# A change to a kernel

A Trainium2 kernel in raw Bass. Each change is traced through the code before it is run; then its result is given, and at the end why.

## The inputs

From the reference program:

~~~python
kernel_name = 'mk_adaln_d2_jaxref_r8_3db664'
~~~

The reference program's inputs, by name, type and shape:

~~~text
L0_attn_x: float32 [32, 256, 128]
L0_attn_Wq: float32 [128, 128]
L0_attn_Wk: float32 [32, 128]
L0_attn_Wv: float32 [32, 128]
L0_attn_Wo: float32 [128, 128]
L0_attn_E: float32 [255, 8]
L0_ffn_Wg: float32 [16, 128]
L0_ffn_W1: float32 [16, 128, 128]
L0_ffn_b1: float32 [16, 128]
L0_ffn_W2: float32 [16, 128, 128]
L0_ffn_b2: float32 [16, 128]
L0_ffn_W3: float32 [16, 128, 128]
L0_ffn_b3: float32 [16, 128]
L0_c: float32 [32, 128]
L0_wmod: float32 [128, 768]
L1_attn_W_in: float32 [512, 128]
L1_attn_conv_w: float32 [256, 1, 4]
L1_attn_conv_b: float32 [256]
L1_attn_W_x: float32 [40, 256]
L1_attn_W_dt: float32 [256, 8]
L1_attn_b_dt: float32 [256]
L1_attn_A_log: float32 [256, 16]
L1_attn_D_param: float32 [256]
L1_attn_W_out: float32 [128, 256]
L1_ffn_weight: float32 [128, 128]
L1_ffn_aux_weight1: float32 [128, 128]
L1_ffn_aux_weight2: float32 [128, 128]
L1_ffn_bias: float32 [128]
L1_c: float32 [32, 128]
L1_wmod: float32 [128, 768]
~~~

## The kernel

This version passes the check below. Parts that the changes do not touch are left out, as marked.

~~~python
from contextlib import ExitStack
import concourse.bass as bass
from concourse import mybir
F32 = mybir.dt.float32
BF16 = mybir.dt.bfloat16
I32 = mybir.dt.int32
ALU = mybir.AluOpType
ACT = mybir.ActivationFunctionType
AX_X = mybir.AxisListType.X
P = 128
B, T, D = 32, 256, 128
PAIRS = B // 2
TOK = 2 * T
TILES = TOK // P
EPS = 1e-5
H, G, HD = 16, 4, 8
QB = 8
NB = T // QB
KROWS = G * HD
QROWS = KROWS + QB * HD
MAX_POS = 128
CHUNKS = 2 * NB // 2
GROUPS = 4
CPG = CHUNKS // GROUPS
BPG = 2 * CPG
PIECES = 4
NE, NG, TOPK, TOPG, ROUTE_SCALE = 16, 4, 4, 2, 2.5
DI, NH, NS, DTR, KC = 256, 2, 16, 8, 4
# ... lines 29 to 35 stand in the diff
IN_SHAPES = [
    ("x", (PAIRS, TOK, D)), ("wq_rep", (P, H * QROWS)), ("wk_t", (P, KROWS)), ("wv_t", (P, P)),
# ... lines 38 to 50 stand in the diff
        def sb(name, shape, dt=F32):
            return ctx.enter_context(nc.sbuf_tensor(name, shape, dt))
        def sem(name):
            s = ctx.enter_context(nc.semaphore(name))
            sems.append(s)
            return s
        bank = [ctx.enter_context(nc.psum_tensor(f"bank{k}", [P, 512], F32)) for k in range(8)]
# ... lines 58 to 63 left out
        w3_t = sb("w3_t", [P, NE, P])
        w2_t = sb("w2_t", [P, NE, P])
        b1_c = sb("b1_c", [P, NE])
        b3_c = sb("b3_c", [P, NE])
        b2_r = sb("b2_r", [SROWS, D])
# ... lines 69 to 78 stand in the diff
        ffn_b = sb("ffn_b", [P, 1])
        ident = sb("ident", [P, P])
        mask_q = sb("mask_q", [QROWS, G, QB])
# ... lines 82 to 88 stand in the diff
        x_a = sb("x_a", [P, TILES, D])
        x_res = sb("x_res", [P, TILES, D])
        st_a = sb("st_a", [P, TILES, 6])
        mv_a = sb("mv_a", [P, TILES, 2])
# ... lines 93 to 136 left out
        few = sb("few", [P, TILES])
        gmax = sb("gmax", [P, TILES, NG])
        beats = sb("beats", [P, TILES, NG, NG])
        ties = sb("ties", [P, TILES, NG, NG])
# ... lines 141 to 151 stand in the diff
        th = [cut(2048 + k * 512, 512) for k in range(2)]
        zh = [cut(5120 + k * 512, 512) for k in range(2)]
        uh = [cut(3072 + k * 512, 512) for k in range(2)]
        w_rest = h_f[:, :]
        w_rows = ao_raw[:, :]
        CONV = 512
        acc = cut(CONV, 1024).rearrange("p (h t) -> p h t", h=NH)
        act_t = cut(CONV + 1024, 1024).rearrange("p (h t) -> p h t", h=NH)
        act_z = cut(CONV + 2048, 1024).rearrange("p (h t) -> p h t", h=NH)
        gz_t = cut(CONV + 3072, 1024).rearrange("p (h t) -> p h t", h=NH)
        sp_e = acc
# ... lines 163 to 174 stand in the diff
        g0 = sem("g0")
        s_silu = sem("s_silu")
        s_mod = sem("s_mod")
        s_modv = sem("s_modv")
        s_nega = sem("s_nega")
        s_dtx = sem("s_dtx")
        s_m1 = sem("s_m1")
        s_m1c = sem("s_m1c")
        s_wc = sem("s_wc")
# ... lines 184 to 187 left out
        wx_dt = y_b[0:DTR, 0:DI]
        wdt_t = y_b[0:DTR, DI:2 * DI]
        sgn = y_a[:, 0:B]
        def flat(t):
            n = len(t.shape)
            return t[:, :] if n == 2 else t[:, :, :].rearrange("p a b -> p (a b)")
        loads = [("wq_rep", flat(wq_rep)), ("wk_t", flat(wk_t)), ("wv_t", flat(wv_t)), ("wo_x", flat(wo_x)),
                 ("e_shift", ke[KROWS:QROWS, :, :].rearrange("p a b -> p (a b)")), ("wg_t", flat(wg_t)),
                 ("w1_t", flat(w1_t)), ("w3_t", flat(w3_t)), ("w2_t", flat(w2_t)), ("b1_c", flat(b1_c)),
                 ("b3_c", flat(b3_c)), ("b2_r", flat(b2_r)), ("c_t", c_t), ("wmod", wmod), ("win_t", flat(win_t)),
                 ("conv_w", flat(conv_w)), ("conv_b", flat(conv_b)), ("wx_bc", flat(wx_bc)), ("wx_dt", wx_dt),
# ... lines 199 to 207 stand in the diff
        def x_pair(p):
            return dram["x"][p].rearrange("(t q) d -> q t d", q=P)
        with nc.Block() as block:
            @block.sync
            def _(sp):
                for name, dst in loads:
                    sp.dma_start(dst, dram[name]).then_inc(loaded, 16)
# ... lines 215 to 220 left out
            def _(pe):
# ... lines 222 to 230 left out
                nc.tensor.matmul(bank[3][:, 0:D], ffn_a1, ffn_w_t, start=True, stop=True).then_inc(s_m1, 1)
                pe.wait_ge(s_m1c, 1)
                nc.tensor.matmul(bank[4][:, 0:D], ffn_m1, ffn_a2, start=True, stop=True).then_inc(s_wc, 1)
            @block.scalar
            def _(act):
                act.wait_ge(loaded, LOADED)
                nc.scalar.activation(c_silu, c_t, ACT.Silu).then_inc(s_silu, 1)
                nc.scalar.activation(neg_a[:, :], neg_a[:, :], ACT.Exp).then_inc(s_nega, 1)
# ... lines 239 to 242 left out
                nc.scalar.activation(ffn_m1, bank[3][:, 0:D], ACT.Copy).then_inc(s_m1c, 1)
# ... lines 244 to 246 left out
            def _(dve):
# ... lines 248 to 254 left out
                for m in range(12):
# ... lines 256 to 260 left out
                    else:
                        nc.vector.tensor_scalar(sgn, src, 0.0, 2.0, ALU.is_ge, ALU.mult).then_inc(s_modv, 1)
                        nc.vector.tensor_scalar(mod[:, m, :], src, -1.0, None, ALU.mult).then_inc(s_modv, 1)
# ... lines 264 to 269 left out
                        nc.vector.scalar_tensor_tensor(mod[:, m, :], sgn, -1.0, mod[:, m, :], ALU.add, ALU.mult).then_inc(s_modv, 1)
                        n += 1
                        dve.wait_ge(s_modv, n)
        xa_in, xr_in = sem("xa_in"), sem("xr_in")
        ke_in = [sem(f"ke_in{q}") for q in range(PIECES)]
        a_st, a_mv, a_sd, a_rstd, a_xn, a_tr, a_h = (sem("a_" + n) for n in ("st", "mv", "sd", "rstd", "xn", "tr", "h"))
        b_st, b_mv, b_sd, b_rstd, b_xn, b_tr, b_h = (sem("b_" + n) for n in ("st", "mv", "sd", "rstd", "xn", "tr", "h"))
        a_k, a_kc, a_v, a_vc, a_q, a_qm = (sem("a_" + n) for n in ("k", "kc", "v", "vc", "q", "qm"))
        a_s, a_max, a_exp, a_t, a_tc, a_pv, a_ao, a_inv, a_dg, a_r, a_on = (
            sem("a_" + n) for n in ("s", "max", "exp", "t", "tc", "pv", "ao", "inv", "dg", "r", "on"))
        a_wo, a_y, a_back, a_res = (sem("a_" + n) for n in ("wo", "y", "back", "res"))
        m_logit, m_exp, m_ch, m_wt, m_cp, m_rest, m_mid, m_parts = (
# ... lines 282 to 292 stand in the diff
            sem(n) for n in ("s_hl", "s_yl", "f_o", "f_y", "f_back", "f_x3", "f_m", "f_t", "f_g", "f_x", "o_out"))
        f_st, f_mv, f_sd, f_rstd, f_xn, f_tr, f_h = (sem("f_" + n) for n in ("st", "mv", "sd", "rstd", "xn", "tr", "h"))
        numbers = sorted(s.num for s in sems)
        assert numbers == list(range(numbers[0], numbers[0] + len(sems)))
        def clear_semaphores():
            with nc.Block() as block:
                @block.sync
                def _(sp):
                    sp.sem_clear(range(numbers[0], numbers[-1] + 1))
# ... lines 302 to 314 left out
        def tile(ap, t):
            return ap[:, t * P:(t + 1) * P]
# ... lines 317 to 330 left out
        def ln_root_gpsimd(pool, L):
            v, y, t, n = L["sd"][:, :], L["rstd"][:, :], L["nw"][:, :], 2
            pool.wait_ge(L["s_mv"], 1)
            nc.gpsimd.tensor_scalar(v, L["mv"][:, :, 1], EPS, None, ALU.add).then_inc(L["s_nw"], 1)
            pool.wait_ge(L["s_nw"], 1)
            nc.gpsimd.tensor_scalar(y.bitcast(I32), v.bitcast(I32), -0.5, float(ROOT_SEED), ALU.mult, ALU.add).then_inc(L["s_nw"], 1)
            for k in range(ROOT_STEPS):
                pool.wait_ge(L["s_nw"], n)
                nc.gpsimd.tensor_tensor(t, v, y, ALU.mult).then_inc(L["s_nw"], 1)
                pool.wait_ge(L["s_nw"], n + 1)
                nc.gpsimd.tensor_tensor(t, t, y, ALU.mult).then_inc(L["s_nw"], 1)
                pool.wait_ge(L["s_nw"], n + 2)
                nc.gpsimd.tensor_scalar(t, t, -0.5, 1.5, ALU.mult, ALU.add).then_inc(L["s_nw"], 1)
                pool.wait_ge(L["s_nw"], n + 3)
                nc.gpsimd.tensor_tensor(y, y, t, ALU.mult).then_inc(L["s_rstd"] if k == ROOT_STEPS - 1 else L["s_nw"], 1)
# ... lines 346 to 357 left out
        def ln_out_scalar(act, L, p, shift, scale, src):
            act.wait_ge(L["s_tr"], 1)
            for b in range(2):
                last = nc.scalar.activation(half(L["h"], b), half(src, b), ACT.Identity, bias=scale_of(shift, p, b),
                                            scale=scale_of(scale, p, b))
            last.then_inc(L["s_h"], 1)
# ... lines 364 to 371 left out
        def tokens(ap):
            return ap.rearrange("p (t d) -> p t d", t=TILES)
        def a_keys_tensor(pe, with_b):
            pe.wait_ge(a_h, 1)
# ... lines 376 to 382 stand in the diff
        def a_keys_scalar(act, after_scores):
            act.wait_ge(a_k, 1)
            if after_scores:
                for q in range(PIECES):
                    act.wait_ge(ke_in[q], 16)
            nc.scalar.activation(k_t[:, :], bank[7][0:KROWS, :], ACT.Copy).then_inc(a_kc, 1)
        def a_values_in_scalar(act):
            act.wait_ge(a_v, 1)
            nc.scalar.activation(v_s[:, :, :], tokens(bank[7])[:, :, 0:KROWS], ACT.Copy).then_inc(a_vc, 1)
        def a_spread_sync(sp, b, q):
            n = NB // PIECES
            sp.dma_start(ke[0:KROWS, q * n:(q + 1) * n, :],
                         half(k_t, b).unsqueeze(1).broadcast_to([KROWS, n, T])).then_inc(ke_in[q], 16)
# ... lines 396 to 402 left out
        def a_query_tensor(pe, u, after_scores):
            b, h = unit(u)
            if u == 0:
                pe.wait_ge(a_kc, 1)
# ... lines 407 to 410 left out
            elif after_scores:
                pe.wait_ge(a_on, GROUPS)
# ... lines 413 to 415 left out
        def a_query_vector(dve, u):
# ... lines 417 to 419 left out
            nc.vector.tensor_tensor(q_st[:, NB * b:NB * (b + 1), h:h + 2, :],
                                    query_bank(u)[0:QROWS, :].rearrange("p (h i a) -> p i h a", h=2, a=QB), m, ALU.mult).then_inc(a_qm, 1)
# ... lines 422 to 426 left out
        def a_chunk_tensor(pe, c, after_f):
            if c < CHUNKS:
# ... lines 429 to 431 left out
                if c >= 2:
                    pe.wait_ge(a_exp, c - 1)
# ... lines 434 to 442 left out
            if g is not None:
                pe.wait_ge(a_dg, g + 1)
                pe.wait_ge(a_ao, g + 1)
# ... lines 446 to 448 left out
            if 0 <= c < CHUNKS:
                pe.wait_ge(a_exp, c + 1)
                if c:
                    pe.wait_ge(a_tc, c)
                elif after_f:
                    pe.wait_ge(s_g, 1)
# ... lines 455 to 459 left out
        def a_values_tensor(pe, g, after_f):
# ... lines 461 to 471 left out
            last.then_inc(a_pv, 1)
# ... lines 473 to 477 left out
        def a_chunk_vector(dve, c):
            g = group_at(c, VALUES)
            if g is not None:
                dve.wait_ge(a_exp, CPG * (g + 1))
# ... lines 482 to 486 left out
                nc.vector.tensor_tensor(dg[:, :, :], rinv[:, cols].unsqueeze(2).broadcast_to([P, BPG, G * QB]),
                                        mask_d[:, :].unsqueeze(1).broadcast_to([P, BPG, G * QB]), ALU.mult).then_inc(a_dg, 1)
            g = group_at(c, SCALED)
            if g is not None:
                dve.wait_ge(a_r, g + 1)
                cols = slice(BPG * g, BPG * (g + 1))
                nc.vector.tensor_tensor(ao[:, cols, :, :].rearrange("p i g a -> p (i g a)"), ao_raw[:, :], inverse_bank(g)[:, :],
                                        ALU.mult).then_inc(a_on, 1)
        def a_chunk_scalar(act, c, after_f):
            k = c - 2
            if 0 <= k < CHUNKS:
# ... lines 498 to 504 stand in the diff
                                     bank[2][:, :].rearrange("p (k c) -> p k c", k=2), ACT.Copy).then_inc(a_tc, 1)
            if c < CHUNKS:
                act.wait_ge(a_max, c + 1)
# ... lines 508 to 513 left out
                last.then_inc(a_exp, 1)
            g = group_at(c, VALUES)
            if g is not None:
                act.wait_ge(a_pv, g + 1)
                if g:
                    act.wait_ge(a_on, g)
                nc.scalar.activation(ao_raw[:, :], bank[3][:, :], ACT.Copy).then_inc(a_ao, 1)
        def a_end_tensor(pe, with_next):
            pe.wait_ge(a_on, GROUPS)
# ... lines 523 to 534 left out
        def a_end_vector(dve, with_b):
# ... lines 536 to 539 left out
            nc.vector.tensor_tensor(x1[:, :, :], x_res[:, :, :], tokens(bank[7]), ALU.add).then_inc(a_res, 1)
# ... lines 541 to 545 left out
        def m_logits_scalar(act):
            act.wait_ge(m_logit, 1)
            nc.scalar.activation(gate[:, :, :], tokens(bank[7])[:, :, 0:NE], ACT.Exp, scale=-1.0).then_inc(m_exp, 1)
# ... lines 549 to 553 left out
        def split_first_scalar(act, src, keep, parts, ready, s_cp):
            act.wait_ge(ready, 1)
            last = nc.scalar.activation(parts[:, :], src[0:SROWS, :], ACT.Copy)
            if keep is not None:
                last = nc.scalar.activation(keep[0:SROWS, :], src[0:SROWS, :], ACT.Copy)
            last.then_inc(s_cp, 1)
        def split_first_vector(dve, src, parts, rest, s_cp, s_rest):
            dve.wait_ge(s_cp, 1)
            nc.vector.tensor_tensor(rest[0:SROWS, :], src[0:SROWS, :], parts[:, :], ALU.subtract).then_inc(s_rest, 1)
        def split_next_scalar(act, parts, rest, s_rest, s_mid):
            act.wait_ge(s_rest, 1)
            for k in range(1, PARTS):
                last = nc.scalar.activation(parts[32 * k:32 * k + 32, :], rest[32 * k:32 * k + 32, :], ACT.Copy)
            last.then_inc(s_mid, 1)
        def split_last_vector(dve, parts, rest, s_mid, s_done):
            dve.wait_ge(s_mid, 1)
            nc.vector.tensor_tensor(parts[64:96, :], rest[64:96, :], parts[64:96, :], ALU.subtract).then_inc(s_done, 1)
# ... lines 571 to 668 left out
        def m_expert_vector(dve, e):
# ... lines 670 to 673 left out
            nc.vector.tensor_tensor(zh[e % 2], zh[e % 2], uh[e % 2], ALU.mult).then_inc(m_b, 1)
            dve.wait_ge(m_wb, e + 1)
            dve.wait_ge(m_b, e + 1)
            nc.vector.tensor_tensor(zh[e % 2], zh[e % 2], bank[6][:, :], ALU.mult).then_inc(m_hh, 1)
        def m_end_scalar(act, p):
            act.wait_ge(m_w2, NE)
# ... lines 680 to 683 left out
        def m_end_vector(dve, after_f):
# ... lines 685 to 687 left out
            nc.vector.tensor_tensor(x_b[:, :, :], x1[:, :, :], tokens(bank[4]), ALU.add).then_inc(b_x, 1)
            dve.wait_ge(b_x, 1)
            ln_stats_vector(dve, LN_S, x_b)
        def s_in_tensor(pe, part):
            pe.wait_ge(n_h, 1)
            for k in (0, 1) if part == 0 else (2, 3):
                nc.tensor.matmul(bank[4 + k][:, :], win_t[:, k * P:(k + 1) * P], h_b[:, :], start=True, stop=True).then_inc(s_xz, 1)
        def s_z_scalar(act, h):
            act.wait_ge(s_xz, NH + h + 1)
            nc.scalar.activation(gz_t[:, h, :], bank[6 + h][:, :], ACT.Tanh, scale=0.5).then_inc(s_z, 1)
        def s_conv_vector(dve, h, part):
            a, x = (ap.rearrange("p (b t) -> p b t", b=2) for ap in (acc[:, h, :], bank[4 + h][:, :]))
            if part == 0:
                dve.wait_ge(s_xz, h + 1)
                nc.vector.tensor_scalar(a, x, conv_w[:, h, KC - 1:KC], None, ALU.mult).then_inc(s_cv, 1)
            for back in (1,) if part == 0 else range(2, KC):
                dve.wait_ge(s_cv, KC * h + back)
                nc.vector.scalar_tensor_tensor(a[:, :, back:], x[:, :, 0:T - back], conv_w[:, h, KC - 1 - back:KC - back],
                                               a[:, :, back:], ALU.mult, ALU.add).then_inc(s_cv, 1)
        def s_conv_scalar(act, h):
            act.wait_ge(s_cv, KC * (h + 1))
            nc.scalar.activation(act_t[:, h, :], acc[:, h, :], ACT.Tanh, bias=conv_b[:, h:h + 1], scale=0.5).then_inc(s_ct, 1)
        def s_half_vector(dve, h):
            dve.wait_ge(s_cv, KC * (h + 1))
            nc.vector.tensor_scalar(act_z[:, h, :], acc[:, h, :], 0.5, conv_b[:, h:h + 1], ALU.mult, ALU.add).then_inc(s_cz, 1)
        def s_gate_vector(dve, h):
            dve.wait_ge(s_cz, h + 1)
            dve.wait_ge(s_ct, h + 1)
            nc.vector.scalar_tensor_tensor(x_conv[:, h, :], act_t[:, h, :], 1.0, act_z[:, h, :], ALU.add, ALU.mult).then_inc(s_xc, 1)
        def s_zgate_vector(dve, h):
            dve.wait_ge(s_z, h + 1)
            nc.vector.scalar_tensor_tensor(z_gate[:, h, :], gz_t[:, h, :], 1.0, bank[6 + h][:, :], ALU.add, ALU.mult).then_inc(s_zg, 1)
        def s_step_tensor(pe, h):
            if h == 0:
                pe.wait_ge(s_xc, NH)
                pe.wait_ge(s_zg, 1)
            for k in range(NH):
                last = nc.tensor.matmul(bank[5 + h][:, :], w_dtx[:, k, h * P:(h + 1) * P], x_conv[:, k, :],
                                        start=(k == 0), stop=(k == NH - 1))
            last.then_inc(s_dtp, 1)
        def s_rows_tensor(pe, with_next):
# ... lines 729 to 736 stand in the diff
        def s_relu_vector(dve, h):
            if h == 0:
                dve.wait_ge(s_zg, NH)
            dve.wait_ge(s_sp1, h + 1)
            nc.vector.tensor_scalar(sp_r[:, h, :], bank[5 + h][:, :], b_dt[:, h:h + 1], 0.0, ALU.add, ALU.max).then_inc(s_spr, 1)
        def s_exp_scalar(act):
            act.wait_ge(s_sp1, NH)
            nc.scalar.activation(sp_e[:, :, :], sp_e[:, :, :], ACT.Exp, scale=-1.0).then_inc(s_sp2, 1)
# ... lines 745 to 747 left out
        def s_step_vector(dve, k):
            if k == 0:
                dve.wait_ge(s_sp2, 1)
                nc.vector.tensor_scalar(sp_u[:, :, :], sp_e[:, :, :], 1.0, None, ALU.add).then_inc(s_spv, 1)
# ... lines 752 to 755 left out
            elif k == 2:
                dve.wait_ge(s_spv, 2)
                dve.wait_ge(s_spr, NH)
                nc.vector.tensor_tensor(sp_r[:, :, :], sp_r[:, :, :], sp_u[:, :, :], ALU.subtract).then_inc(s_spv, 1)
            else:
                dve.wait_ge(s_spv, 3)
                dve.wait_ge(s_sp3, 1)
# ... lines 763 to 860 stand in the diff
                                           ALU.mult, ALU.add).then_inc(s_yv, 1)
        def f_out_tensor(pe):
            pe.wait_ge(s_yv, NH)
            for k in range(NH):
                last = nc.tensor.matmul(bank[3][:, :], wout_t[:, k, :], z_gate[:, k, :], start=(k == 0), stop=(k == NH - 1))
# ... lines 866 to 872 left out
        def f_res_vector(dve):
            dve.wait_ge(f_back, 1)
            nc.vector.tensor_tensor(x_b[:, :, :], x_b[:, :, :], tokens(bank[3]), ALU.add).then_inc(f_x3, 1)
# ... lines 876 to 891 left out
        def f_end_vector(dve):
            dve.wait_ge(f_back, 2)
            nc.vector.tensor_tensor(x_b[:, :, :], x_b[:, :, :], tokens(bank[3]), ALU.add).then_inc(f_x, 1)
# ... lines 895 to 900 left out
            return slot - PREP0 + FEW
        def exp_of(slot):
            if slot < PREP0:
# ... lines 904 to 911 stand in the diff
                f_res_tensor(pe)
            elif slot == 10:
                ln_tensor(pe, LN_F, bank[3])
# ... lines 915 to 925 left out
        def projection_vector(dve, slot, p):
# ... lines 927 to 931 left out
                ln_norm_vector(dve, LN_F, x_b)
            elif slot == 12:
                f_gate_vector(dve, p)
# ... lines 935 to 942 stand in the diff
                m_down_tensor(pe, NE - 1)
            if k == AT["back"]:
                m_back_tensor(pe)
            if k == AT["turned"]:
# ... lines 947 to 951 left out
            if k == AT["dt0"]:
                s_step_tensor(pe, 0)
            if k == AT["dt1"]:
# ... lines 955 to 963 stand in the diff
            if k == AT["turned"]:
                ln_out_scalar(act, LN_S, p, 6 + SA, 6 + CA, bank[4])
            for h in range(NH):
                if k == AT["tanh_z"] + 2 * h:
# ... lines 968 to 970 left out
                if k == AT["step"] + h:
                    s_step_scalar(act, h)
            if k == AT["exp"]:
# ... lines 974 to 985 stand in the diff
            if k == AT["norm"]:
                ln_norm_vector(dve, LN_S, x_b)
            for h in range(NH):
                if k == AT["conv"] + 2 * h:
# ... lines 990 to 995 left out
                    s_zgate_vector(dve, h)
                if k == AT["step"] + h:
                    s_relu_vector(dve, h)
# ... lines 999 to 1008 stand in the diff
                    pe.wait_ge(s_cv, NH * KC)
                ln_tensor(pe, LN_A, bank[4])
            if k == AT["keys"]:
                a_keys_tensor(pe, with_b)
# ... lines 1013 to 1017 left out
        def next_vector(dve, k):
# ... lines 1019 to 1021 left out
            if k == AT["next_norm"]:
                ln_norm_vector(dve, LN_A, x_a)
        TAIL = (CHUNKS + VALUES, CHUNKS + INVERSE, CHUNKS + SCALED)
        BESIDE = dict(end=3, back=4, add=4, norm=5, turned=6, logits=7, choice=8)
# ... lines 1026 to 1036 stand in the diff
                if n == BESIDE["back"]:
                    a_back_tensor(pe)
                if n == BESIDE["turned"]:
                    ln_tensor(pe, LN_B, bank[7])
                if n == BESIDE["logits"]:
                    m_logits_tensor(pe)
                if n == SPLIT0:
                    m_route_tensor(pe)
# ... lines 1045 to 1081 left out
        def turn(ps, pn, pb, pf, further_loads=()):
            slots = range(SLOTS)
            scan = range(NS if ps is not None or pb is not None or pn is not None else 0)
            with nc.Block() as block:
                @block.sync
                def _(sp):
                    if pn is not None:
                        sp.dma_start(x_a[:, :, :], x_pair(pn)).then_inc(xa_in, 16)
                    for name, dst in further_loads:
                        sp.dma_start(dst, dram[name]).then_inc(loaded_late, 16)
                    if ps is not None:
                        sp.dma_start(x_res[:, :, :], x_pair(ps)).then_inc(xr_in, 16)
                    if pf is not None:
                        sp.wait_ge(f_x, 1)
                        sp.dma_start(out[pf].rearrange("(t q) d -> q t d", q=P), x_b[:, :, :]).then_inc(o_out, 16)
                    if ps is not None:
                        for q in range(PIECES):
                            sp.wait_ge(a_s, CHUNKS // 2 // PIECES * (q + 1))
                            a_spread_sync(sp, 1, q)
                    if pn is not None:
                        if ps is not None:
                            sp.wait_ge(a_s, CHUNKS)
# ... lines 1104 to 1109 stand in the diff
                    if pf is not None:
                        sp.wait_ge(o_out, 16)
                @block.gpsimd
                def _(pool):
# ... lines 1114 to 1125 left out
                def _(pe):
                    if pb is not None:
                        m_up_tensor(pe, 0)
                    for slot in slots:
# ... lines 1130 to 1139 left out
                            a_chunk_tensor(pe, chunk_of(slot), pf is not None)
                        if pb is not None and slot < NE:
                            m_expert_tensor(pe, slot)
                    for n in scan:
# ... lines 1144 to 1163 stand in the diff
                        if pf is not None:
                            projection_scalar(act, slot, pf)
                        if pb is not None:
                            if slot < NE:
                                m_expert_scalar(act, slot)
                            else:
                                prepare_scalar(act, slot - PREP0, pb)
                        if pn is not None:
                            next_scalar(act, slot - PREP0, pn, ps is not None)
# ... lines 1173 to 1183 stand in the diff
                    if pf is not None:
                        for n in range(NS - LATE, NS):
                            s_scan_vector(dve, n)
                    for slot in slots:
# ... lines 1188 to 1217 left out
        with nc.Block() as block:
            @block.sync
            def _(sp):
                sp.wait_ge(loaded_late, LOADED_LATE)
# ... lines 1222 to 1228 left out
def kernel(**inputs):
# ... lines 1230 to 1233 left out
    one = np.float32
    def cols(w):
        return w.transpose(2, 0, 1).reshape(w.shape[2], -1)
    def halves(w):
        return w.reshape(NH, P, -1).transpose(1, 0, 2).reshape(P, -1)
# ... lines 1239 to 1248 left out
    w_x = f["L1_attn_W_x"]
    rows = np.arange(QROWS)
    mask_q = np.zeros((QROWS, G, QB), one)
# ... lines 1252 to 1256 left out
    ha = np.arange(P)
    mask_d = ((ha[:, None] // QB // (H // G) == np.arange(G * QB)[None, :] // QB)
              & (ha[:, None] % QB == np.arange(G * QB)[None, :] % QB)).astype(one)
    sel_r = (ha[:, None] // QB % (H // G) == np.arange(P)[None, :] // 32).astype(one)
# ... lines 1261 to 1267 stand in the diff
        "wg_t": np.tile(f["L0_ffn_Wg"].T, (1, P // NE)), "w1_t": cols(f["L0_ffn_W1"]), "w3_t": cols(f["L0_ffn_W3"]),
# ... lines 1269 to 1279 stand in the diff
    for name, shape in IN_SHAPES:
        v = np.ascontiguousarray(arrays[name].reshape(shape))
# ... lines 1282 to 1287 stand in the diff
~~~

## The check

Each version is built for the chip and then run in the instruction-level simulator with its race detector on. The run must end, and the outputs must be finite and agree with the reference within bounds. A version can fail by a data race, a semaphore race, a deadlock, NaN or inf, wrong values, a read of memory that it has not written, or a refusal by the build. The simulator fills memory that was never written with NaN and refuses most reads of bytes that still belong to an earlier tile.

## Change 1, to the kernel above

~~~diff
--- before.py
+++ after.py
@@ -29,7 +29,10 @@
 PARTS = 3
 SROWS = PARTS * 32
 LATE = 2
-RING = 6
+RING = 4
+DG = 8
+GPB = 2
+SUBS = 4
 ROOT_SEED = 0x5F3759DF
 ROOT_STEPS = 3
 SA, CA, GA, SB, CB, GB = range(6)
@@ -38,13 +41,13 @@
     ("wo_x", (P, G * D)), ("e_shift", (QB * HD, NB * T)), ("wg_t", (P, P)), ("w1_t", (P, NE * P)),
     ("w3_t", (P, NE * P)), ("w2_t", (P, NE * P)), ("b1_c", (P, NE)), ("b3_c", (P, NE)), ("b2_r", (SROWS, D)),
     ("c_t", (P, 2 * B)), ("wmod", (P, 2 * 6 * D)), ("win_t", (P, 2 * DI)), ("conv_w", (P, NH * KC)),
-    ("conv_b", (P, NH)), ("wx_bc", (P, NH * SROWS)), ("wx_dt", (DTR, DI)), ("wdt_t", (DTR, DI)),
-    ("b_dt", (P, NH)), ("a_log", (P, NH * NS)), ("d_par", (P, NH)), ("wout_t", (P, NH * D)),
+    ("conv_b", (P, NH)), ("wx_bc", (P, NH * 2 * P)), ("wx_dt", (DTR, DI)), ("wdt_t", (DTR, DI)),
+    ("b_dt", (P, NH)), ("a_log", (P, DI // DG)), ("d_par", (P, NH)), ("wout_t", (P, NH * D)),
     ("ffn_w_t", (P, D)), ("ffn_a1", (P, D)), ("ffn_a2", (P, D)), ("ffn_b", (P, 1)),
     ("ident", (P, P)), ("mask_q", (QROWS, G * QB)), ("mask_d", (P, G * QB)), ("sel_r", (P, P)),
-    ("tie", (P, NG * NG)), ("sel_n", (SROWS, 32 * P)),
+    ("tie", (P, NG * NG)), ("sel_n", (SROWS, NE * P)), ("sel_d", (P, SUBS * 32)),
 ]
-def build(nc, dram, out):
+def build(nc, dram, out, dt_rows):
     ctx = ExitStack()
     with ctx:
         sems = []
@@ -69,10 +72,10 @@
         win_t = sb("win_t", [P, 2 * DI])
         conv_w = sb("conv_w", [P, NH, KC])
         conv_b = sb("conv_b", [P, NH])
-        wx_bc = sb("wx_bc", [P, NH, SROWS])
+        wx_bc = sb("wx_bc", [P, NH, 2 * P])
         w_dtx = sb("w_dtx", [P, NH, DI])
         b_dt = sb("b_dt", [P, NH])
-        neg_a = sb("neg_a", [P, NH * NS])
+        neg_a = sb("neg_a", [P, DI // DG])
         d_par = sb("d_par", [P, NH])
         wout_t = sb("wout_t", [P, NH, D])
         ffn_w = sb("ffn_w", [P, D])
@@ -82,7 +85,8 @@
         mask_d = sb("mask_d", [P, G * QB])
         sel_r = sb("sel_r", [P, P])
         tie = sb("tie", [P, NG * NG])
-        sel_n = sb("sel_n", [SROWS, 32, P], BF16)
+        sel_n = sb("sel_n", [SROWS, NE, P], BF16)
+        sel_d = sb("sel_d", [P, SUBS, 32])
         mod = sb("mod", [P, 12, B])
         eps_c = sb("eps_c", [P, 1])
         zero64 = sb("zero64", [P, NE])
@@ -141,11 +145,11 @@
         grank = sb("grank", [P, TILES, NG])
         we96 = sb("we96", [P, TILES, SROWS])
         w_parts = sb("w_parts", [SROWS, TOK], BF16)
-        bc_parts = sb("bc_parts", [SROWS, TOK], BF16)
+        c_t128 = sb("c_t128", [P, TOK])
         x_conv = sb("x_conv", [P, NH, TOK])
         z_gate = sb("z_gate", [P, NH, TOK])
-        dt_s = sb("dt_s", [P, NH, TOK])
-        dt_x = sb("dt_x", [P, NH, TOK])
+        dtp = sb("dtp", [P, NH, 2, TOK])
+        dt_s, dt_x = dtp[:, :, 0, :], dtp[:, :, 1, :]
         work = sb("work", [P, 6 * 1024])
         def cut(lo, n):
             return work[:, lo:lo + n]
@@ -163,12 +167,10 @@
         sp_l = act_t
         sp_u = act_z
         sp_r = gz_t
-        bc_rest = cut(5120, 512)
-        da = [cut(k * 1024, 1024).rearrange("p (h t) -> p h t", h=NH) for k in range(2)]
-        ring = [cut(2048 + k * 1024, 1024).rearrange("p (h t) -> p h t", h=NH) for k in range(3)]
+        da_late = [cut(k * 512, 512) for k in range(2 * LATE)]
         spare = probs_t[:, :, :, :].rearrange("p k i c -> p (k i c)")
-        ring += [spare[:, k * 1024:(k + 1) * 1024].rearrange("p (h t) -> p h t", h=NH) for k in range(RING - 3)]
-        c_s = [cut(5120 + k * 512, 512) for k in range(2)] + [spare[:, 3072 + k * 512:3584 + k * 512] for k in range(2)]
+        ring = [r.rearrange("p (g r t) -> p g r t", g=GPB, r=2)
+                for r in (cut(2048, 2048), cut(4096, 2048), spare[:, 0:2048], spare[:, 2048:4096])]
         loaded_late = ctx.enter_context(nc.semaphore("loaded_late"))
         loaded = sem("loaded")
         cleared = sem("cleared")
@@ -199,9 +201,9 @@
                  ("wdt_t", wdt_t), ("b_dt", flat(b_dt)), ("a_log", flat(neg_a)), ("d_par", flat(d_par)),
                  ("wout_t", flat(wout_t)), ("ffn_w_t", ffn_w_t), ("ffn_a1", ffn_a1), ("ffn_a2", ffn_a2),
                  ("ffn_b", flat(ffn_b)), ("ident", flat(ident)), ("mask_q", flat(mask_q)), ("mask_d", flat(mask_d)),
-                 ("sel_r", flat(sel_r)), ("tie", flat(tie)), ("sel_n", flat(sel_n))]
+                 ("sel_r", flat(sel_r)), ("tie", flat(tie)), ("sel_n", flat(sel_n)), ("sel_d", flat(sel_d))]
         late_names = ("w1_t", "w3_t", "w2_t", "e_shift", "sel_n", "win_t", "wo_x", "wout_t", "wx_bc", "wg_t", "b2_r", "b3_c",
-                      "mask_d", "sel_r", "tie")
+                      "mask_d", "sel_r", "tie", "sel_d")
         late_loads = [load for load in loads if load[0] in late_names]
         loads = [load for load in loads if load[0] not in late_names]
         LOADED, LOADED_LATE = 16 * len(loads), 16 * len(late_loads)
@@ -282,11 +284,13 @@
             sem("m_" + n) for n in ("logit", "exp", "ch", "wt", "cp", "rest", "mid", "parts"))
         m_h1, m_h3, m_wb, m_tz, m_u, m_a, m_b, m_hh, m_w2 = (sem("m_" + n) for n in ("h1", "h3", "wb", "tz", "u", "a", "b", "hh", "w2"))
         b_y, b_back, b_x = sem("b_y"), sem("b_back"), sem("b_x")
-        s_xz, s_z, s_zg, s_cv, s_cz, s_ct, s_xc, s_bc, s_bcc, s_bcr, s_bcm, s_bcp = (
-            sem("s_" + n) for n in ("xz", "z", "zg", "cv", "cz", "ct", "xc", "bc", "bcc", "bcr", "bcm", "bcp"))
+        s_xz, s_z, s_zg, s_cv, s_cz, s_ct, s_xc, s_bt, s_ctp, s_cc = (
+            sem("s_" + n) for n in ("xz", "z", "zg", "cv", "cz", "ct", "xc", "bt", "ctp", "cc"))
         s_dtp, s_spr, s_sp1, s_sp2, s_sp3, s_spv, s_dt = (sem("s_" + n) for n in ("dtp", "spr", "sp1", "sp2", "sp3", "spv", "dt"))
-        s_bb, s_cb, s_da, s_cs, s_dbx, s_h, s_hc, s_hs, s_late, s_y, s_g, s_yv = (
-            sem("s_" + n) for n in ("bb", "cb", "da", "cs", "dbx", "h", "hc", "hs", "late", "y", "g", "yv"))
+        s_da, s_dbx, s_h, s_hc, s_late, s_y, s_g, s_yv = (
+            sem("s_" + n) for n in ("da", "dbx", "h", "hc", "late", "y", "g", "yv"))
+        s_rows_out = sem("s_rows_out")
+        s_in = [sem(f"s_in{k}") for k in range(RING)]
         a_nw, n_nw, f_nw = sem("a_nw"), sem("n_nw"), sem("f_nw")
         n_st, n_mv, n_sd, n_rstd, n_xn, n_tr, n_h = (sem("n_" + n) for n in ("st", "mv", "sd", "rstd", "xn", "tr", "h"))
         s_hl, s_yl, f_o, f_y, f_back, f_x3, f_m, f_t, f_g, f_x, o_out = (
@@ -376,7 +380,9 @@
             if with_b:
                 pe.wait_ge(s_zg, NH)
             nc.tensor.matmul(bank[7][0:KROWS, :], wk_t[:, :], h_a[:, :], start=True, stop=True).then_inc(a_k, 1)
-        def a_values_in_tensor(pe):
+        def a_values_in_tensor(pe, with_b):
+            if with_b:
+                pe.wait_ge(s_cc, 1)
             for t in range(TILES):
                 last = nc.tensor.matmul(tile(bank[7], t), tile(h_a, t), wv_t[:, :], start=True, stop=True)
             last.then_inc(a_v, 1)
@@ -498,7 +504,7 @@
                 if k and k % CPG == 0:
                     act.wait_ge(a_pv, k // CPG)
                 elif k == 0 and after_f:
-                    act.wait_ge(s_hl, LATE + 1)
+                    act.wait_ge(s_yl, LATE)
                 act.wait_ge(a_t, k + 1)
                 i0 = 2 * (k % CPG)
                 nc.scalar.activation(probs_t[:, :, i0:i0 + 2, :].rearrange("p k i c -> p k (i c)"),
@@ -729,8 +735,16 @@
             if with_next:
                 pe.wait_ge(a_h, 1)
             for k in range(NH):
-                last = nc.tensor.matmul(bank[4][0:SROWS, :], wx_bc[:, k, :], x_conv[:, k, :], start=(k == 0), stop=(k == NH - 1))
-            last.then_inc(s_bc, 1)
+                last = nc.tensor.matmul(bank[4][:, :], wx_bc[:, k, 0:P], x_conv[:, k, :], start=(k == 0), stop=(k == NH - 1))
+            last.then_inc(s_bt, 1)
+            if with_next:
+                pe.wait_ge(a_kc, 1)
+            for k in range(NH):
+                last = nc.tensor.matmul(bank[7][:, :], wx_bc[:, k, P:2 * P], x_conv[:, k, :], start=(k == 0), stop=(k == NH - 1))
+            last.then_inc(s_ctp, 1)
+        def s_rows_scalar(act):
+            act.wait_ge(s_ctp, 1)
+            nc.scalar.activation(c_t128[:, :], bank[7][:, :], ACT.Copy).then_inc(s_cc, 1)
         def s_step_scalar(act, h):
             act.wait_ge(s_dtp, h + 1)
             nc.scalar.activation(sp_e[:, h, :], bank[5 + h][:, :], ACT.Abs, bias=b_dt[:, h:h + 1]).then_inc(s_sp1, 1)
@@ -763,98 +777,89 @@
                 nc.vector.tensor_tensor(dt_s[:, :, :], sp_r[:, :, :], sp_l[:, :, :], ALU.add).then_inc(s_dt, 1)
                 dve.wait_ge(s_dt, 1)
                 nc.vector.tensor_tensor(dt_x[:, :, :], dt_s[:, :, :], x_conv[:, :, :], ALU.mult).then_inc(s_dt, 1)
-        def segments(ap):
-            return ap.rearrange("p h (b t) -> p (h b) t", b=2)
-        def b_bank(n):
-            return bank[4 if n % 2 == 0 else 1]
-        def s_b_tensor(pe, n):
+        def rows_of(n, g):
+            half_, r = n // (NS // 2), n % (NS // 2)
+            return half_, r // 2, 2 * (r % 2) + g
+        def group_of(n, g):
+            half_, sub, quad = rows_of(n, g)
+            return 16 * half_ + 4 * quad + sub
+        def decay_bank(n, g):
+            if n >= NS - LATE:
+                return da_late[GPB * (n - (NS - LATE)) + g]
+            return bank[1 if g == 0 else 5][:, :]
+        def two(ap):
+            return ap.rearrange("p (b t) -> p b t", b=2)
+        def s_store_sync(sp):
+            sp.wait_ge(s_dt, 2)
+            sp.dma_start(dt_rows.rearrange("(h p) t -> p h t", h=NH), dtp[:, :, :, :].rearrange("p h r t -> p h (r t)")).then_inc(
+                s_rows_out, 16)
+            sp.wait_ge(s_rows_out, 16)
+        def s_fetch_sync(sp, n, with_scores):
+            if n >= RING:
+                sp.wait_ge(s_y, n - RING + 1)
+            if n == 2 and with_scores:
+                sp.wait_ge(a_pv, GROUPS)
+            for g in range(GPB):
+                j = group_of(n, g)
+                sp.dma_start(ring[n % RING][:, g, :, :].rearrange("p r t -> p (r t)"),
+                             dt_rows[DG * j:DG * (j + 1), :].unsqueeze(0).broadcast_to([NS, DG, 2 * TOK])).then_inc(s_in[n % RING], 16)
+        def landed(n):
+            return 16 * GPB * (n // RING + 1)
+        def s_sum_tensor(pe, n, with_scores):
+            if n == 0 and with_scores:
+                pe.wait_ge(a_ao, GROUPS)
+            if n < NS - LATE:
+                pe.wait_ge(s_hc, n + 1)
+            else:
+                pe.wait_ge(s_hl, n - (NS - LATE) + 1)
+            for g in range(GPB):
+                half_, sub, quad = rows_of(n, g)
+                last = nc.tensor.matmul(bank[2 + half_][32 * quad:32 * quad + 32, :], sel_d[:, sub, :], ring[n % RING][:, g, 1, :],
+                                        start=(sub == 0), stop=(sub == SUBS - 1))
+            last.then_inc(s_y if n < NS - LATE else s_yl, 1)
+        def s_decay_scalar(act, n):
             if n == 0:
-                pe.wait_ge(s_bcp, 1)
-            elif n >= 2:
-                pe.wait_ge(s_dbx, n - 1)
-            nc.tensor.matmul(b_bank(n)[:, :], sel_n[:, n, :], bc_parts[:, :], start=True, stop=True).then_inc(s_bb, 1)
-        def s_c_tensor(pe, n):
-            if n == 0:
-                pe.wait_ge(s_sp1, 1)
-                pe.wait_ge(s_spr, 1)
-            else:
-                pe.wait_ge(s_cs, n)
-            nc.tensor.matmul(bank[5][:, :], sel_n[:, NS + n, :], bc_parts[:, :], start=True, stop=True).then_inc(s_cb, 1)
-        assert LATE == 2
-        PAIRS_N = NS // 2
-        ADDED = (3, 4, 5, 6, PAIRS_N - 1)
-        SUM_AT = (4, 5, 8, 10, 12, 14, 15)
-        def sum_at(n):
-            return [k for k in range(PAIRS_N - 1) if SUM_AT[k] == n]
-        def s_sum_tensor(pe, k, with_scores):
-            if k == 0 and with_scores:
-                pe.wait_ge(a_ao, GROUPS)
-            if k == PAIRS_N - 1:
-                pe.wait_ge(s_hl, LATE + 1)
-            elif k in ADDED:
-                pe.wait_ge(s_hs, ADDED.index(k) + 1)
-            else:
-                pe.wait_ge(s_hc, 2 * k + 2)
-            states = (2 * k,) if k in ADDED else (2 * k, 2 * k + 1)
-            for h in range(NH):
-                for n in states:
-                    last = nc.tensor.matmul(bank[2 + h][:, :], ident[:, :], ring[n % RING][:, h, :], start=(n == 0),
-                                            stop=(n == NS - 2))
-            last.then_inc(s_y if k < PAIRS_N - 1 else s_yl, 1)
-        def s_decay_scalar(act, n):
-            if n < 2:
-                act.wait_ge(s_dt, 1)
-            if n >= 2:
-                act.wait_ge(s_h, n - 1)
-            for h in range(NH):
-                last = nc.scalar.activation(segments(da[n % 2])[:, 2 * h:2 * h + 2, 1:], segments(dt_s[:, :, :])[:, 2 * h:2 * h + 2, 1:],
-                                            ACT.Exp, scale=neg_a[:, h * NS + n:h * NS + n + 1])
-            last.then_inc(s_da, 1)
-        def s_c_scalar(act, n):
-            act.wait_ge(s_cb, n + 1)
-            if n >= len(c_s):
-                act.wait_ge(s_hc, n - len(c_s) + 1)
-            nc.scalar.activation(c_s[n % len(c_s)], bank[5][:, :], ACT.Copy).then_inc(s_cs, 1)
+                act.wait_ge(s_dt, 3)
+            act.wait_ge(s_in[n % RING], landed(n))
+            for g in range(GPB):
+                if n and n < NS - LATE:
+                    act.wait_ge(s_h, GPB * (n - 1) + g + 1)
+                j = group_of(n, g)
+                nc.scalar.activation(two(decay_bank(n, g))[:, :, 1:], two(ring[n % RING][:, g, 0, :])[:, :, 1:],
+                                     ACT.Exp, scale=neg_a[:, j:j + 1]).then_inc(s_da, 1)
         def s_input_vector(dve, n, with_scores):
-            dve.wait_ge(s_bb, n + 1)
             if n == 0:
                 dve.wait_ge(s_dt, 2)
-                for k in range(2):
-                    last = nc.vector.memset(segments(da[k])[:, :, 0:1], 0.0)
+                if with_scores:
+                    dve.wait_ge(a_exp, CHUNKS)
+                for ap in [bank[1][:, :], bank[5][:, :]] + da_late:
+                    last = nc.vector.memset(two(ap)[:, :, 0:1], 0.0)
                 last.then_inc(s_dt, 1)
-            if n == 3 and with_scores:
-                dve.wait_ge(a_pv, GROUPS)
-            if n >= RING:
-                dve.wait_ge(s_y, (n - RING) // 2 + 1)
-            nc.vector.tensor_tensor(ring[n % RING], dt_x[:, :, :], b_bank(n)[:, :].unsqueeze(1).broadcast_to([P, NH, TOK]),
-                                    ALU.mult).then_inc(s_dbx, 1)
+                dve.wait_ge(s_bt, 1)
+            dve.wait_ge(s_in[n % RING], landed(n))
+            r = ring[n % RING][:, :, 1, :]
+            nc.vector.tensor_tensor(r, r, bank[4][:, :].unsqueeze(1).broadcast_to([P, GPB, TOK]), ALU.mult).then_inc(s_dbx, 1)
         def s_scan_vector(dve, n):
             if n < NS - LATE:
                 dve.wait_ge(s_dbx, n + 1)
-                dve.wait_ge(s_da, n + 1)
-            if n == 0:
-                dve.wait_ge(s_dt, 3)
-            r = ring[n % RING].rearrange("p h t -> p (h t)")
-            nc.vector.tensor_tensor_scan(r, da[n % 2].rearrange("p h t -> p (h t)"), r, 0.0, ALU.mult,
-                                         ALU.add).then_inc(s_h if n < NS - LATE else s_late, 1)
+            for g in range(GPB):
+                if n < NS - LATE:
+                    dve.wait_ge(s_da, GPB * n + g + 1)
+                r = ring[n % RING][:, g, 1, :]
+                nc.vector.tensor_tensor_scan(r, decay_bank(n, g), r, 0.0, ALU.mult,
+                                             ALU.add).then_inc(s_h if n < NS - LATE else s_late, 1)
         def s_read_gpsimd(pool, n):
             late = n - (NS - LATE)
             if late < 0:
-                pool.wait_ge(s_h, n + 1)
-                pool.wait_ge(s_cs, n + 1)
+                pool.wait_ge(s_h, GPB * (n + 1))
+                pool.wait_ge(s_cc, 1)
             else:
-                pool.wait_ge(s_late, late + 1)
-            r = ring[n % RING]
-            nc.gpsimd.tensor_tensor(r, r, c_s[n % len(c_s)].unsqueeze(1).broadcast_to([P, NH, TOK]),
+                pool.wait_ge(s_late, GPB * (late + 1))
+            r = ring[n % RING][:, :, 1, :]
+            nc.gpsimd.tensor_tensor(r, r, c_t128[:, :].unsqueeze(1).broadcast_to([P, GPB, TOK]),
                                     ALU.mult).then_inc(s_hc if late < 0 else s_hl, 1)
-            if n % 2 and n // 2 in ADDED:
-                if late < 0:
-                    pool.wait_ge(s_hc, n + 1)
-                else:
-                    pool.wait_ge(s_hl, late + 1)
-                nc.gpsimd.tensor_tensor(ring[(n - 1) % RING], ring[(n - 1) % RING], r, ALU.add).then_inc(s_hs if late < 0 else s_hl, 1)
         def s_end_vector(dve, h):
-            dve.wait_ge(s_yl, 1)
+            dve.wait_ge(s_yl, LATE)
             nc.vector.scalar_tensor_tensor(z_gate[:, h, :], z_gate[:, h, :], 0.5, bank[2 + h][:, :], ALU.mult, ALU.mult).then_inc(s_g, 1)
             dve.wait_ge(s_g, h + 1)
             nc.vector.scalar_tensor_tensor(z_gate[:, h, :], x_conv[:, h, :], d_par[:, h:h + 1], z_gate[:, h, :],
@@ -904,8 +909,8 @@
                 return slot // 2 if slot % 2 else None
             return chunk_of(slot)
         def projection_tensor(pe, slot):
-            if slot == 3:
-                s_sum_tensor(pe, PAIRS_N - 1, False)
+            if slot in (2, 3):
+                s_sum_tensor(pe, NS - LATE + slot - 2, False)
             elif slot == 6:
                 f_out_tensor(pe)
             elif slot == 7:
@@ -935,8 +940,7 @@
             elif slot == 14:
                 f_end_vector(dve)
         AT = dict(down=1, gate=1, back=3, add=4, norm=7, turned=9, in_x=10, in_z=11, conv=10, tanh_z=11, tanh_x=12,
-                  silu=14, dt0=16, dt1=17, bc=20, step=17, exp=18, log=20, add_log=20, split=21, split_rest=22,
-                  split_next=23, split_last=24, decay=24, first=24, next_stats=3, next_norm=5, next_turned=14,
+                  silu=14, dt0=16, dt1=17, bc=20, step=17, exp=18, log=20, add_log=20, copy_c=21, next_stats=3, next_norm=5, next_turned=14,
                   next_out=15, keys=18, keys_out=19)
         def prepare_tensor(pe, k, with_next):
             if k == AT["down"]:
@@ -955,9 +959,6 @@
                 s_step_tensor(pe, 1)
             if k == AT["bc"]:
                 s_rows_tensor(pe, with_next)
-            if k == AT["first"]:
-                s_b_tensor(pe, 0)
-                s_c_tensor(pe, 0)
         def prepare_scalar(act, k, p):
             if k == AT["gate"]:
                 m_end_scalar(act, p)
@@ -974,12 +975,8 @@
                 s_exp_scalar(act)
             if k == AT["log"]:
                 s_log_scalar(act)
-            if k == AT["split"]:
-                split_first_scalar(act, bank[4], None, bc_parts, s_bc, s_bcc)
-            if k == AT["split_next"]:
-                split_next_scalar(act, bc_parts, bc_rest, s_bcr, s_bcm)
-            if k == AT["decay"]:
-                s_decay_scalar(act, 0)
+            if k == AT["copy_c"]:
+                s_rows_scalar(act)
         def prepare_vector(dve, k, after_f):
             if k == AT["add"]:
                 m_end_vector(dve, after_f)
@@ -999,10 +996,6 @@
             for part in range(4):
                 if k == AT["add_log"] + part:
                     s_step_vector(dve, part)
-            if k == AT["split_rest"]:
-                split_first_vector(dve, bank[4], bc_parts, bc_rest, s_bcc, s_bcr)
-            if k == AT["split_last"]:
-                split_last_vector(dve, bc_parts, bc_rest, s_bcm, s_bcp)
         def next_tensor(pe, k, with_b):
             if k == AT["next_turned"]:
                 if with_b:
@@ -1026,11 +1019,11 @@
         ROUTE0, ROUTE_IN = BESIDE["choice"], 5
         SPLIT0 = ROUTE0 + -(-ROUTE_STEPS // ROUTE_IN)
         assert SPLIT0 + 3 <= NS == UNITS
-        def start_tensor(pe, n, ps, pn):
+        def start_tensor(pe, n, ps, pn, pb):
             if ps is not None and n < len(TAIL):
                 a_chunk_tensor(pe, TAIL[n], False)
             if pn is not None and n == 1:
-                a_values_in_tensor(pe)
+                a_values_in_tensor(pe, pb is not None)
             if ps is not None:
                 if n == BESIDE["end"]:
                     a_end_tensor(pe, pn is not None)
@@ -1104,6 +1097,10 @@
                         sp.wait_ge(a_kc, 1)
                         for q in range(PIECES):
                             a_spread_sync(sp, 0, q)
+                    if pb is not None:
+                        s_store_sync(sp)
+                        for n in range(NS):
+                            s_fetch_sync(sp, n, ps is not None)
                     for q in range(PIECES):
                         if ps is not None or pn is not None:
                             sp.wait_ge(ke_in[q], 16 if ps is None or pn is None else 32)
@@ -1144,20 +1141,13 @@
                         if pn is not None and n < LONE:
                             a_query_tensor(pe, n, ps is not None)
                         if n == 0:
-                            if pb is not None:
-                                s_b_tensor(pe, 1)
-                            start_tensor(pe, 0, ps, pn)
-                        if pb is not None and n + 2 < NS:
-                            s_b_tensor(pe, n + 2)
-                        if pb is not None and n + 1 < NS:
-                            s_c_tensor(pe, n + 1)
+                            start_tensor(pe, 0, ps, pn, pb)
                         if n:
-                            start_tensor(pe, n, ps, pn)
+                            start_tensor(pe, n, ps, pn, pb)
                             if pn is not None and LONE <= n + 1 < UNITS:
                                 a_query_tensor(pe, n + 1, ps is not None)
-                            if pb is not None:
-                                for k in sum_at(n):
-                                    s_sum_tensor(pe, k, ps is not None)
+                            if pb is not None and n >= 2:
+                                s_sum_tensor(pe, n - 2, ps is not None)
                 @block.scalar
                 def _(act):
                     for slot in slots:
@@ -1173,11 +1163,10 @@
                         if ps is not None and exp_of(slot) is not None:
                             a_chunk_scalar(act, exp_of(slot), pf is not None)
                     if pb is not None:
-                        s_c_scalar(act, 0)
+                        s_decay_scalar(act, 0)
                     for n in scan:
                         if pb is not None and n + 1 < NS:
                             s_decay_scalar(act, n + 1)
-                            s_c_scalar(act, n + 1)
                         start_scalar(act, n, ps, pn)
                 @block.vector
                 def _(dve):
@@ -1261,7 +1250,8 @@
     j = np.arange(NG)
     tie = np.tile((j[None, :] < j[:, None]).astype(one).reshape(1, -1), (P, 1))
     bf16 = mybir.dt.np(BF16)
-    sel_n = np.repeat((np.arange(SROWS)[:, None] % 32 == np.arange(32)[None, :]), P, axis=1).astype(bf16)
+    sel_n = np.repeat((np.arange(SROWS)[:, None] % 32 == np.arange(NE)[None, :]), P, axis=1).astype(bf16)
+    sel_d = (np.arange(P)[:, None, None] % DG + DG * np.arange(SUBS)[None, :, None] == np.arange(32)[None, None, :]).astype(one)
     arrays = {
         "x": f["L0_attn_x"], "wq_rep": np.tile(wq.transpose(2, 0, 1), (1, 1, QROWS // HD)), "wk_t": f["L0_attn_Wk"].T,
         "wv_t": np.tile(f["L0_attn_Wv"].T, (1, P // KROWS)), "wo_x": wo_x, "e_shift": e_shift,
@@ -1269,11 +1259,11 @@
         "w2_t": cols(f["L0_ffn_W2"]), "b1_c": f["L0_ffn_b1"].T, "b3_c": f["L0_ffn_b3"].T, "b2_r": b2,
         "c_t": np.concatenate([f["L0_c"].T, f["L1_c"].T], 1), "wmod": np.concatenate([f["L0_wmod"], f["L1_wmod"]], 1),
         "win_t": f["L1_attn_W_in"].T, "conv_w": halves(f["L1_attn_conv_w"][:, 0, :]), "conv_b": halves(f["L1_attn_conv_b"][:, None]),
-        "wx_bc": halves(np.tile(w_x[DTR:].T, (1, PARTS))), "wx_dt": w_x[:DTR], "wdt_t": f["L1_attn_W_dt"].T,
-        "b_dt": halves(f["L1_attn_b_dt"][:, None]), "a_log": halves(f["L1_attn_A_log"]), "d_par": halves(f["L1_attn_D_param"][:, None]),
+        "wx_bc": halves(np.repeat(w_x[DTR:].T, DG, axis=1)), "wx_dt": w_x[:DTR], "wdt_t": f["L1_attn_W_dt"].T,
+        "b_dt": halves(f["L1_attn_b_dt"][:, None]), "a_log": f["L1_attn_A_log"].reshape(DI // DG, DG, NS).transpose(2, 1, 0), "d_par": halves(f["L1_attn_D_param"][:, None]),
         "wout_t": halves(f["L1_attn_W_out"].T), "ffn_w_t": f["L1_ffn_weight"].T, "ffn_a1": f["L1_ffn_aux_weight1"],
         "ffn_a2": f["L1_ffn_aux_weight2"], "ffn_b": f["L1_ffn_bias"][:, None], "ident": np.eye(P, dtype=one),
-        "mask_q": mask_q, "mask_d": mask_d, "sel_r": sel_r, "tie": tie, "sel_n": sel_n,
+        "mask_q": mask_q, "mask_d": mask_d, "sel_r": sel_r, "tie": tie, "sel_n": sel_n, "sel_d": sel_d,
     }
     nc = bacc.Bacc("TRN2", target_bir_lowering=False, num_devices=1)
     dram, given = {}, {}
@@ -1282,6 +1272,7 @@
         given[f"in_{name}"] = v
         dram[name] = nc.dram_tensor(f"in_{name}", shape, BF16 if name == "sel_n" else F32, kind="ExternalInput").ap()
     out = nc.dram_tensor("out", (PAIRS, TOK, D), F32, kind="ExternalOutput").ap()
-    build(nc, dram, out)
+    dt_rows = nc.dram_tensor("dt_rows", (DI, 2 * TOK), F32, kind="Internal").ap()
+    build(nc, dram, out, dt_rows)
     r = run(nc, [given], core_ids=[0])
     return r.results[0]["out"].reshape(B, T, D)
~~~

### Trace

1. The hunks in order.
 - Constants: RING 6 to 4; new DG=8, GPB=2, SUBS=4.
 - Inputs: wx_bc becomes (P, NH*256), a_log (P, 32), sel_n (96, 16*128), new sel_d (P, 4*32); `build` gains `dt_rows`.
 - SBUF: c_t128 replaces bc_parts; dt_s and dt_x become strided views of dtp [P, NH, 2, TOK].
 - work cuts: da_late at 0..2048; ring at 2048..4096, 4096..6144 and two spare slots in probs_t.
 - Semaphores: s_bt, s_ctp, s_cc, s_rows_out, s_in[4] replace s_bc.., s_bb, s_cb, s_cs, s_hs.
 - a_values_in_tensor waits s_cc; a_chunk_scalar k==0 waits s_yl LATE.
 - s_rows_tensor writes banks 4 and 7; s_rows_scalar copies bank 7.
 - Scan: decay in banks 1 and 5 or da_late, DMA store and fetch, products, selection matmuls into banks 2 and 3.
 - Schedules in projection, prepare, start and turn follow.

2. Layout. State n gives groups g=0,1; `rows_of` gives half n//8, r=n%8, sub r//2, quad 2*(r%2)+g. `group_of` = 16*half+4*quad+sub. n=0: j=0 and 4. n=1: 8 and 12. n=15: half 1, sub 3, quads 2 and 3, j=27 and 31. All 32 groups occur once. Group j holds channels 8j..8j+7, that is, within the half, 32*quad+8*sub. sel_d maps partition p to p%8+8*sub, and the output goes to 32*quad, which agrees. Partition = state*8+channel: the fetch broadcasts [NS, DG, 1024], and wx_bc repeats each state 8 times, first B in 128 columns, then C. a_log reshaped (32,8,16) and transposed (2,1,0) gives [16,8,32], partition state*8+channel. These agree.

3. neg_a: `activation(neg_a[:, :], ..., ACT.Exp)` gives a positive exp(A_log); the sign is left out at lines 239–254, under s_nega. neg_a stays [P,32]. A `neg_a[:, :]` multiplication would be unaffected.

4. Matmul groups in one bank. Is `start=(sub == 0)` safe with quads opened at different times? Quad q is its own 32-partition quadrant, and the Trainium skill's PSUM page says groups in different quadrants of a bank are independent. For half 0: n=0 starts quads 0,1; n=1 starts quads 2,3; n=6,7 stop them. Output partition start 96 with 32 rows is a column tile. K is 128 on all, so one row tile. Closed.

5. Store. `dtp[:, :, :, :].rearrange("p h r t -> p h (r t)")` is [P, NH, 1024]; dt_rows viewed (h p) t without naming p first yields "h p t".
 Line: `dt_rows.rearrange("(h p) t -> p h t", h=NH)` gives p,h,t. Shapes agree. sp waits s_dt>=2, so both dt_s and dt_x are complete. The fetches follow `sp.wait_ge(s_rows_out, 16)`, so DRAM is ordered. Per-turn counters: s_rows_out is in `sems`, cleared per turn like the others.
 The `half` views dt_s[:, :, :] stay [P, NH, TOK].

6. Counts on s_dt: dt_s add raises it to 1, dt_x to 2, the memset to 3. s_store_sync waits 2; s_decay_scalar n=0 waits 3. The memset's `last.then_inc` covers six memsets on one engine, and the Vector queue is in order.

7. Ring space. ring[0] = work 2048..4096, ring[1] = 4096..6144; CONV buffers act_t 1536..2560, act_z 2560..3584, gz_t 3584..4608. Readers of sp_l (act_t), sp_u (act_z), sp_r (gz_t): all feed dt_s, done before s_dt=1. The fetch comes after s_dt 2. act_t also read by s_gate_vector earlier on Vector. Expert buffers th, zh, uh in 2048..6144: their last readers precede the conv chain. w_rest/w_rows live in h_f/ao_raw, outside.
 da_late 0..2048 overlaps acc 512..1536 (sp_e): read by Ln/sp_u and add before s_dt; the memset follows. Closed.

8. Spare slots in probs_t. n=2 fetch waits a_pv GROUPS on sp when scores run; n=3 follows on that queue. For the next turn: act waits `s_yl, LATE` before writing probs_t, and late states 14,15 sit in slots 2,3, whose readers are the sum matmuls. s_yl rises once each, so 2 covers both. Banks 2: a_t for chunk 0 waits s_g 1. Good.

9. The fetch queue for n>=4 waits `s_y, n-RING+1`: n=4 needs s_y 1, n=15 needs 12; s_y reaches 14. Could sp block? Before the store sp waits a_s and, for pn, a_kc spreads. Sequence: a_kc needs a_k, which waits s_zg and keys at k=18; s_rows_tensor at k=20 waits a_kc with_next. Scalar: keys_out k=19 before copy_c k=21. Acyclic. After the ring, sp waits ke_in, and all is issued already. s_y 1 needs the sum at n=2 in the scan loop, on PE; sum 0 waits a_ao GROUPS, set by start_scalar at n<=2 or so. The n=2 fetch needs a_pv GROUPS: TAIL is issued at n=0..2 of the PE scan, sum 0 at n=2 after start_tensor(2). act's s_decay_scalar(n+1) at n=0 needs s_in[1], not blocked; at n=1 it is s_decay_scalar(2), which waits s_in[2], which waits a_pv GROUPS.

10. Does a_pv GROUPS then depend on Scalar beyond that point? VALUES chunk TAIL[0] = CHUNKS+VALUES is in start_tensor n=0, whose a_values_tensor needs the a_tc of the last chunks; the Scalar copy for chunk CHUNKS-1 is at c=CHUNKS+1. Whether the slots cover it is in left-out lines. The old code had the same Vector wait at n=3 (`a_pv, GROUPS`), with Scalar gated by s_h one state behind. PE n=0 carries the values chunk before any sum. PE n=1 has a_values_in_tensor waiting s_cc, from copy_c in the slots. Scalar a_ao comes in start_scalar, probably n=0, before s_decay_scalar(2). No cycle shows.

11. Banks 1 and 5. Decay bank 1: previously `b_bank(1)`; scores use bank 1, guarded by Vector `a_exp, CHUNKS` before memset, and Scalar decay after s_dt 3. Bank 5: s_relu_vector and Abs read it; the memset follows s_dt 2, which follows s_spr; Abs precedes s_sp1. Does the next turn's work touch banks 1, 5 during the scan? Query banks: `query_bank(u)` is left out; the old code held bank 5 for C and banks 1, 4 for B, so those three were kept out. Bank 7: C matmul waits a_kc, values wait s_cc. BESIDE work on bank 7 starts after n>=3, PE order behind.

12. Bank collisions in the scan. Scalar writes bank 1 with decay n (g=0) after `s_h, 2*(n-1)+1`, i.e. scan (n-1,g=0) finished reading. Vector reads bank 5 then: a different bank. Scan (n,g) waits s_da 2n+g+1; at n=0 Scalar writes bank 1 then 5 while Vector's memsets are done through s_dt 3. Decay for n=14,15 goes to da_late without an s_h wait; the SBUF slots are distinct. But `s_da` counts still rise in order. The final scans n=14,15 run in the next turn after the barrier, with da_late in work 0..2048. s_input for 14, 15 runs in the earlier turn under landed(14)=16*2*4=128, s_in[2] count: n=2,6,10,14, 2 each, 8*16=128.

13. Semaphore sharing: s_in[k] has two DMAs in flight, and the waits are at 32m. Next n's fetch on the same slot waits s_y, after both landed. A wait for 32m needs all, so the sharing the Trainium skill's DMA page warns about does not bite.
 Ring write versus readers: the fetch for n waits s_y n-3, from the sum of n-4, which reads only r=1; decay reads r=0 earlier, and the scan waited s_da. s_y transitively covers s_hc, s_h, s_da. Vector's multiply r=1 and Scalar's exp r=0 are disjoint bytes.

14. s_read_gpsimd waits s_h 2(n+1), s_h reaching 28 at n=13. s_sum late waits s_hl 1, 2. In the next turn, s_hl for n=14 needs s_late 2, n=15 s_late 4; four scans supply them. projection slots 2, 3 sum them; s_end waits s_yl 2. Does the per-turn clear reset s_late? It is in sems. Pool's late read has no wait on c_t128, but the Block end orders it; c_t128 is rewritten at copy_c, after slots 2–3.

15. z_gate, x_conv: unchanged. Vector multiply takes one SBUF and one PSUM input (bank 4). The scan takes decay from PSUM and r from SBUF: one PSUM input, legal. Bank 4: is it written in the scan by others? It was B's bank before. At the next turn, experts use bank 4 after the barrier.

16. Space: ke and old sizes are not fully printed. Growth: wx_bc 512−192=320 floats (+1280 B), sel_n −4096 B, sel_d +512, c_t128 2048−1024, neg_a same: net −1280 B or so. dtp equals two halves.
 The a_log load dst is flat 2-D; sel_d is late, with first use in PE's scan after `loaded_late` (left-out Block precedes).

17. Weighing: counts, slots and layouts close. The riskiest access is the DMA overwrite of ring slots in probs_t, closed by `sp.wait_ge(a_pv, GROUPS)`, and the later refill, closed by `s_y, n - RING + 1`. Left-out lines on query banks and the neg_a sign remain unproven. The forecast is a pass.

Verdict before the run: it passes the check (chance of passing: 69 in 100).

### Result

The version failed with a data race.

~~~text
PsumBankConflict: PSUM bank conflict (core 0): PE WRITE(bank7) and the earlier DVE READ(bank7) both use PSUM bank 7, partitions 0-31, and nothing orders them: the earlier instruction is DVE instruction #4366 and engine PE is only synchronized with DVE instructions through #4365.
Prior Instruction I-7867 : DVE TensorScalarPtr wait:S[s_z]>=2 out=[dt.float32@z_gate_set+512:[[1024, 128], [1, 512]]] in=[dt.float32@work_set+4096:[[6144, 128], [1, 512]], 1, dt.float32@bank7_set:[[512, 128], [1, 512]]] op0=AluOpType.add reverse0=False op1=AluOpType.mult reverse1=False apply_transpose=False is_tensor_scalar_addr=False is_scalar_tensor_tensor=True is_tensor_tensor_scan=False negate_second_output=False  update:S[s_zg]++1
Current Instruction I-7395 :  PE Matmult out=[dt.float32@bank7_set:[[512, 128], [1, 512]]] in=[dt.float32@x_conv_set:[[1024, 128], [1, 512]], dt.float32@wx_bc_set+128:[[512, 128], [1, 128]]] start_tensor_calc=True stop_tensor_calc=False tile_size=(128, 128) tile_position=(0, 0) 
Prior Instruction Traceback:
  File
~~~

## Trying a fix

The message says that a Matmult on PE, the first of the pair with `wx_bc[:, k, P:2 * P]`, writes bank 7 and is not ordered after DVE's read of bank 7 in `s_zgate_vector` for h=1, the instruction that raises `s_zg`. PE is synchronized one DVE instruction short of it. In `s_step_tensor` PE waits for `s_zg` 1 only, which covers h=0 and bank 6. The change put a second product, into bank 7, in `s_rows_tensor`. Its `a_kc` wait stands under `with_next`; there `a_keys_tensor` has already waited for `s_zg` NH on PE. Without a next pair and without scores nothing does so. A repair has to order every C product after both gate reads. One wait before the bank 7 loop supplies that and holds up neither the B product nor the steps. The bank 4 product follows `s_xc` NH, after the convolution's reads of that bank.

~~~diff
--- before.py
+++ after.py
@@ -738,4 +738,5 @@
                 last = nc.tensor.matmul(bank[4][:, :], wx_bc[:, k, 0:P], x_conv[:, k, :], start=(k == 0), stop=(k == NH - 1))
             last.then_inc(s_bt, 1)
+            pe.wait_ge(s_zg, NH)
             if with_next:
                 pe.wait_ge(a_kc, 1)
~~~

`s_zg` reaches NH only after DVE has read banks 6 and 7, so the new wait orders the C product after I-7867. DVE needs neither `s_bt` nor `s_ctp` before those gates, and `s_relu_vector` already waits for the same count, so no cycle should arise. No count or space changes. The remaining risk is a second fault in the scan: the new users of banks 1 and 5, or the four-slot ring against the left-out order of the Vector loop. Chance of passing: 69 in 100.

The patched version passed the check.

The run confirms that `pe.wait_ge(s_zg, NH)` ahead of the C product removes the conflict, and that neither the scan nor the four-slot ring fails the check; the patched version was not run on a chip. The patch cures the fault. Where a next pair is present the wait repeats one that `a_keys_tensor` makes, and in the turn with neither a next pair nor scores it puts the C product after the second gate read.

## Why change 1 failed

The rule is the message's: accesses of two engines to one bank and the same partitions need an order. In a turn without a next pair, `s_rows_tensor` wrote only bank 4 before the change, and `s_xc` covers the convolution's reads of it, so `s_zg` 1 was enough for PE up to that point. A chip would be exposed too: the Trainium skill's PSUM page says that a TensorE write and a VectorE read in one bank and quadrant at once raise `PSUM_COLLISION` and mostly spoil the read; a write landing first would also replace z. Whether the two meet in time was not run.

The trace in hindsight. Step 11 went wrong. It dismissed bank 7 with "C matmul waits a_kc, values wait s_cc", though the diff prints `if with_next:` directly above `pe.wait_ge(a_kc, 1)`. The case without a next pair was never traced by hand. Step 9 repeated the `with_next` condition without drawing it out. No step listed the earlier readers of bank 7 as a bank newly written by `s_rows_tensor`.

Step 15 called x_conv and z_gate unchanged and so passed over the read of `bank[6 + h]` that fills z_gate. Step 16 rests the order for sel_d on a Block that waits for `loaded_late`; that wait is printed, but its place before the scan is not shown. Its total holds, with `c_t128` counted against `bc_parts` in BF16: 1280 − 4096 + 512 + 1024 is −1280 B.

To carry over. When a change writes a PSUM bank at a new place, list every access that another engine makes to that bank on the same partitions and find what orders each one against the new write under every setting of the optional flags, since a wait under `if with_next:` protects nothing in the turn without a next pair.
